# A change to a kernel

A Trainium2 kernel in Tile for eight cores. Each change is traced through the code before it is run; then its result is given, and at the end why.

## The inputs

From the reference program:

~~~python
kernel_name = 'mk_conv_seq_d2_conv_nchw128_168794'
~~~

The reference program's inputs, by name, type and shape, before any split over the cores:

~~~text
x: bfloat16 [4, 128, 64, 64]
L0_conv_g_w: bfloat16 [64, 128]
L0_conv_g_b: bfloat16 [64]
L0_conv_theta_w: bfloat16 [64, 128]
L0_conv_theta_b: bfloat16 [64]
L0_conv_phi_w: bfloat16 [64, 128]
L0_conv_phi_b: bfloat16 [64]
L0_conv_W_w: bfloat16 [128, 64]
L0_conv_W_b: bfloat16 [128]
L1_conv_Wq: bfloat16 [128, 128]
L1_conv_bq: bfloat16 [128]
L1_conv_Wk: bfloat16 [128, 128]
L1_conv_bk: bfloat16 [128]
L1_conv_Wv: bfloat16 [128, 128]
L1_conv_bv: bfloat16 [128]
~~~

## The kernel

This version passes the check below.

~~~python
import concourse.bass as bass
import concourse.tile as tile
from concourse import mybir
from concourse.libnrt import (
    TRN2_NUM_CORES_PER_NODE,
    PhysicalAddress,
    get_dma_mask_from_physical,
    logical_to_physical_core_id,
)
import numpy as np
import ml_dtypes
BF = mybir.dt.bfloat16
F32 = mybir.dt.float32
ALU = mybir.AluOpType
ACTF = mybir.ActivationFunctionType
ET = mybir.EngineType
NODE = TRN2_NUM_CORES_PER_NODE
def input_shard_spec():
    return {}
def _same_map():
    a = [logical_to_physical_core_id(l, 0, trn_type="TRN2") for l in range(NODE)]
    b = [logical_to_physical_core_id(l, 1, trn_type="TRN2") for l in range(NODE)]
    return a == b
def _peer(arm, rank):
    lg = arm.logical - arm.logical % 8 + rank
    ph = logical_to_physical_core_id(lg, arm.node_id_4 & 1, trn_type="TRN2")
    pa = PhysicalAddress.from_phys(ph)
    return pa.rid, pa.pnc, get_dma_mask_from_physical(arm.pa.phys, ph)
def kernel(tc: tile.TileContext, ins: dict, outs: list) -> None:
    nc = tc.nc
    from contextlib import ExitStack
    with ExitStack() as st:
        _body(tc, nc, ins, outs[0], st)
def _body(tc, nc, ins, out, st):
    cst = st.enter_context(tc.sbuf_pool(name="cst", bufs=1))
    ppool = st.enter_context(tc.sbuf_pool(name="pp", bufs=6))
    wk = st.enter_context(tc.sbuf_pool(name="wk", bufs=2))
    ps_pool = st.enter_context(tc.psum_pool(name="ps", bufs=3))
    acc_pool = st.enter_context(tc.psum_pool(name="acc", bufs=1))
    def T(shape, dt, name):
        return cst.tile(shape, dt, name=name)
    idt = nc.inline_tensor(np.eye(128, dtype=ml_dtypes.bfloat16), name="idt")
    ident = T([128, 128], BF, "ident")
    wnat = T([128, 3, 128], BF, "wnat")
    wn0 = T([64, 3, 128], BF, "wn0")
    wwn = T([128, 128], BF, "wwn")
    warm = T([128, 512], BF, "warm")
    nc.vector.memset(warm[:], 1.0)
    nc.gpsimd.dma_start(out=wn0[:, 0, :], in_=ins["L0_conv_theta_w"][:, :])
    nc.gpsimd.dma_start(out=wn0[:, 1, :], in_=ins["L0_conv_phi_w"][:, :])
    nc.scalar.dma_start(out=ident[:], in_=idt[:, :])
    pid = nc.sync.partition_id()
    xv = ins["x"].rearrange("b c (h y) w -> c b h (y w)", h=2)
    b_, h_ = pid // 2, pid % 2
    o_ = 1 - h_
    xo0 = T([128, 512], BF, "xo0")
    xoR = T([128, 3, 512], BF, "xoR")
    xtA = T([128, 4, 512], BF, "xtA")
    def ldx(dst, hh, a, n):
        nc.sync.dma_start(out=dst.rearrange("p (a b t) -> p a b t", a=1, b=1),
                          in_=xv[:, bass.ds(b_, 1), bass.ds(hh, 1), a:a + n])
    ldx(xo0[:], h_, 0, 512)
    ldx(xoR[:].rearrange("p a t -> p (a t)"), h_, 512, 1536)
    ldx(xtA[:].rearrange("p a t -> p (a t)"), o_, 0, 2048)
    xo = [xo0[:]] + [xoR[:, j, :] for j in range(3)]
    xs = xo + [xtA[:, j, :] for j in range(4)]
    thb = T([128, 1], BF, "thb")
    gb = T([128, 2], BF, "gb")
    wb = T([128, 1], BF, "wb")
    bq = T([128, 1], BF, "bq")
    bv = T([128, 1], BF, "bv")
    def col(name):
        return ins[name].rearrange("(p o) -> p o", o=1)
    nc.scalar.dma_start(out=thb[0:64, :], in_=col("L0_conv_theta_b"))
    nc.scalar.dma_start(out=thb[64:128, :], in_=col("L0_conv_theta_b"))
    nc.scalar.dma_start(out=wn0[:, 2, :], in_=ins["L0_conv_g_w"][:, :])
    g = [T([128, 4, 66], BF, f"g{j}") for j in range(8)]
    v = [T([128, 4, 130], BF, f"v{j}") for j in range(8)]
    for j in range(8):
        nc.gpsimd.memset(g[j][:, :, 64:66], 1.0)
    nc.gpsimd.memset(gb[:], 0.0)
    for j in range(8):
        nc.gpsimd.memset(v[j][:, :, 128:130], 1.0)
    nc.sync.dma_start(out=wwn[:, 0:64], in_=ins["L0_conv_W_w"][:, :])
    nc.sync.dma_start(out=wwn[:, 64:128], in_=ins["L0_conv_W_w"][:, :])
    nc.sync.dma_start(out=wnat[:, 0, :], in_=ins["L1_conv_Wq"][:, :])
    nc.sync.dma_start(out=wnat[:, 1, :], in_=ins["L1_conv_Wv"][:, :])
    nc.sync.dma_start(out=wnat[:, 2, :], in_=ins["L1_conv_Wk"][:, :])
    nc.sync.dma_start(out=gb[0:64, 0:1], in_=col("L0_conv_g_b"))
    nc.sync.dma_start(out=wb[:], in_=col("L0_conv_W_b"))
    nc.sync.dma_start(out=bq[:], in_=col("L1_conv_bq"))
    nc.sync.dma_start(out=bv[:], in_=col("L1_conv_bv"))
    ones = T([128, 2], BF, "ones")
    nc.vector.memset(ones[:], 1.0)
    NB = 8
    x1o = [T([128, 512], BF, f"x1o{j}") for j in range(4)]
    x1t = [T([128, 512], BF, f"x1t{j}") for j in range(4)]
    W8 = [256] * (NB - 1) + [260]
    rbuf = [T([128, 8, W8[j]], BF, f"rbuf{j}") for j in range(NB)]
    stat = rbuf[NB - 1][:, :, 256:260]
    for j in range(NB):
        nc.gpsimd.memset(rbuf[j][:].rearrange("p a t -> p (a t)").bitcast(F32), 0.0)
    nc.gpsimd.memset(stat, 1.0)
    coll = st.enter_context(
        tc.collective(
            replica_groups=[list(range(8))],
            shared_outs=[t[:] for t in x1t + rbuf + v[4:]],
            sems=4 + NB,
        )
    )
    arms = NODE if _same_map() else 4 * NODE
    def bits(m):
        return bin(m).count("1")
    def send_x1(j):
        for arm in tc.SwitchCoreId([ET.Pool], n=arms):
            r = arm.logical % 8
            rid, pnc, mask = _peer(arm, r ^ 1)
            coll.remote_dma_fused([
                bass.RemoteDMATransfer(
                    dma_engine_mask=mask, srcs=[x1o[j][:]],
                    dsts=[bass.Dst(x1t[j][:], rid=rid, pnc=pnc, write_sem=coll.sems[j].sem)],
                ),
            ])
            coll.remote_dma_fused([
                bass.RemoteDMATransfer(
                    dma_engine_mask=mask, srcs=[v[j][:]],
                    dsts=[bass.Dst(v[4 + j][:], rid=rid, pnc=pnc, write_sem=coll.sems[j].sem)],
                ),
            ])
            coll.wait_inc(coll.sems[j], 2 * bits(mask), acquire=[x1t[j][:], v[4 + j][:]])
    def send_out(j):
        for arm in tc.SwitchCoreId([ET.Pool], n=arms):
            r = arm.logical % 8
            if r:
                rid, pnc, mask = _peer(arm, 0)
                coll.remote_dma_fused([
                    bass.RemoteDMATransfer(
                        dma_engine_mask=mask, srcs=[rbuf[j][:, 0, :]],
                        dsts=[bass.Dst(rbuf[j][:, r, :], rid=rid, pnc=pnc, write_sem=coll.sems[4 + j].sem)],
                    )
                ])
            else:
                me = arm.pa.phys
                lg0 = arm.logical
                tot = 0
                for o in range(1, 8):
                    po = logical_to_physical_core_id(lg0 + o, arm.node_id_4 & 1, trn_type="TRN2")
                    tot += bits(get_dma_mask_from_physical(po, me))
                coll.wait_inc(coll.sems[4 + j], tot, acquire=[rbuf[j][:]])
    def PS(name):
        return ps_pool.tile([128, 1024], F32, name="ps", tag="ps")
    def AB(k):
        return acc_pool.tile([128, 512], F32, name=f"acc{k}", tag=f"acc{k}")
    wT = T([128, 3, 128], BF, "wT")
    wT1 = T([128, 2, 128], BF, "wT1")
    wwT = T([128, 2, 128], BF, "wwT")
    wbt = T([128, 1], F32, "wbt")
    ksc = T([128, 1], F32, "ksc")
    bqf = T([128, 1], F32, "bqf")
    thf = T([128, 1], F32, "thf")
    bvf = T([128, 1], F32, "bvf")
    def warmup(n):
        p = AB(0)
        for k in range(n):
            nc.tensor.matmul(p[:], warm[:, 0:128], warm[:], start=True, stop=True)
    def prep0():
        warmup(6)
        pw = [ps_pool.tile([128, 16, 128], BF, name="pw", tag="ps") for _ in range(2)]
        for k in range(2):
            for d in range(2):
                nc.tensor.transpose(pw[k][:, 0, d * 64:d * 64 + 64], wn0[:, k, :], ident[0:64, 0:64])
        nc.vector.tensor_copy(wT[:, 0, :], pw[0][:, 0, :])
        nc.scalar.copy(wT[:, 1, :], pw[1][:, 0, :])
        nc.vector.tensor_copy(thf[:], thb[:])
        warmup(2)
    def prep_g():
        pg = ps_pool.tile([128, 16, 128], BF, name="pg", tag="ps")
        nc.tensor.transpose(pg[:, 0, 0:64], wn0[:, 2, :], ident[0:64, 0:64])
        nc.vector.tensor_copy(wT[:, 2, 0:64], pg[:, 0, 0:64])
    def prep1():
        pw2 = ps_pool.tile([128, 16, 128], BF, name="pw2", tag="ps")
        for k in range(2):
            nc.tensor.transpose(pw2[:, k, :], wnat[:, k, :], ident[:])
        nc.tensor.transpose(pw2[:, 2, :], wwn[:], ident[:])
        nc.vector.memset(wwT[:], 0.0)
        nc.vector.tensor_copy(wT1[:], pw2[:, 0:2, :])
        nc.vector.tensor_copy(wwT[0:64, 0, :], pw2[0:64, 2, :])
        nc.vector.tensor_copy(wwT[64:128, 1, :], pw2[64:128, 2, :])
    def prep2():
        pw3 = PS("pw3")
        nc.tensor.matmul(pw3[:, 0:2], wwT[:, 0, :], gb[:], start=True, stop=False, skip_group_check=True)
        nc.tensor.matmul(pw3[:, 4:6], wnat[:, 2, :], ones[:], start=False, stop=True, skip_group_check=True)
        nc.vector.tensor_scalar(wbt[:], pw3[:, 0:1], wb[:], None, op0=ALU.add)
        nc.vector.tensor_scalar(ksc[:], pw3[:, 4:5], float(128.0 ** -0.5), None, op0=ALU.mult)
        nc.vector.tensor_copy(bqf[:], bq[:])
        nc.vector.tensor_copy(bvf[:], bv[:])
    th = [T([128, 512], BF, f"th{j}") for j in range(4)]
    ph = [T([128, 512], BF, f"ph{j}") for j in range(8)]
    q1 = [T([128, 512], BF, f"q1{j}") for j in range(4)]
    x1s = x1o + x1t
    def first():
        for h in range(2):
            p = PS("p")
            c = slice(h * 256, h * 256 + 256)
            nc.tensor.matmul(p[:, 0:256], wT[:, 0, :], xo[0][:, c], start=True, stop=True)
            nc.tensor.matmul(p[:, 512:768], wT[:, 1, :], xo[0][:, c], start=True, stop=True)
            if h == 0:
                nc.vector.tensor_scalar(th[0][:, c], p[:, 0:256], thb[:], None, op0=ALU.add)
                nc.vector.tensor_copy(ph[0][:, c], p[:, 512:768])
            else:
                nc.scalar.activation(th[0][:, c], p[:, 0:256], ACTF.Identity, bias=thf[:])
                nc.scalar.copy(ph[0][:, c], p[:, 512:768])
    def proj_theta(j):
        p = PS("p")
        nc.tensor.matmul(p[:, 0:512], wT[:, 0, :], xo[j], start=True, stop=True)
        nc.vector.tensor_scalar(th[j][:], p[:, 0:512], thb[:], None, op0=ALU.add)
    def proj_kv(j, phi=True):
        p = PS("p")
        if phi:
            nc.tensor.matmul(p[:, 0:512], wT[:, 1, :], xs[j], start=True, stop=True)
        for k in range(4):
            nc.tensor.matmul(p[:, 512 + 64 * k:576 + 64 * k], xs[j][:, k * 128:(k + 1) * 128],
                             wT[:, 2, 0:64], start=(k == 0), stop=(k == 3), skip_group_check=True)
        if phi:
            nc.vector.tensor_copy(ph[j][:], p[:, 0:512])
        nc.vector.tensor_copy(g[j][:, :, 0:64], p[:, 512:768].rearrange("p (k i) -> p k i", k=4))
    G = []
    seg_first, seg_last, seg_kind, bank = set(), set(), {}, {}
    l0n = [0] * 4
    def A(n, qb):
        for _ in range(n):
            G.append(("0", qb, l0n[qb]))
            l0n[qb] += 1
    nseg = {}
    seg_no = [0]
    fin = [False]
    def B(qq, *chs, start=True, end=True):
        for k, ch in enumerate(chs):
            i = len(G)
            G.append(("1", qq, ch))
            if k == 0 and start:
                seg_first.add(i)
                seg_no[0] += 1
            bank[i] = seg_no[0] % 2 if fin[0] and qq not in (2, 3) else 1
            if k == len(chs) - 1 and end:
                seg_last.add(i)
                seg_kind[i] = nseg.get(qq, 0)
                nseg[qq] = nseg.get(qq, 0) + 1
    for _ in range(4):
        A(2, 0); A(2, 1)
    A(8, 0); A(8, 1)
    A(6, 2); B(0, 0, 4); A(2, 2); B(1, 0, 4); A(2, 2); B(2, 0, 4, end=False); A(2, 2); B(2, 1, 5, start=False)
    A(2, 2); B(3, 0, 4, 1, 5); A(2, 2)
    A(6, 3); B(0, 1, 5); A(2, 3); B(1, 1, 5); A(2, 3)
    B(4, 0, 4, end=False); A(2, 3); B(4, 1, 5, 2, 6, start=False); A(2, 3); B(0, 2, 6)
    A(2, 3); B(5, 0, 4, 1, 5, 2, 6)
    fin[0] = True
    seg_no[0] = 1
    B(1, 2, 6); B(2, 2, 6); B(3, 2, 6); B(6, 0, 4, 1, 5, 2, 6, 3, 7)
    for qq in range(6):
        B(qq, 3, 7)
    B(7, 0, 4, 1, 5, 2, 6, 3, 7)
    NG = len(G)
    assert NG == 128 and l0n == [16] * 4
    cover = {}
    for k in G:
        assert k not in cover
        cover[k] = 1
    e0 = [G.index(("0", qb, 15)) for qb in range(4)]
    pst, pt, acc = {}, {}, {}
    part = {}
    done = set()
    def S(i):
        L, qb, c = G[i]
        p = PS("p")
        pst[i] = p
        if L == "0":
            ch, half = divmod(c, 2)
            for t in range(2):
                k = half * 2 + t
                lo = 64 * t
                nc.tensor.matmul(p[:, t * 512:(t + 1) * 512], ph[ch][lo:lo + 64, k * 128:(k + 1) * 128],
                                 th[qb][lo:lo + 64, :], start=True, stop=True)
        else:
            assert ("q", qb // 2) in done, (i, G[i])
            qs = q1[qb // 2][:, (qb % 2) * 256:(qb % 2) * 256 + 256]
            for k in range(4):
                nc.tensor.matmul(p[:, k * 256:(k + 1) * 256], x1s[c][:, k * 128:(k + 1) * 128], qs,
                                 start=(k % 2 == 0), stop=(k % 2 == 1), skip_group_check=True)
    def EXP(i):
        pt[i] = ppool.tile([128, 1024], BF, name="pt", tag="pt")
        nc.scalar.activation(pt[i][:], pst.pop(i)[:], ACTF.Exp)
    def PV(i):
        L, qb, c = G[i]
        p = pt.pop(i)
        if L == "0":
            if c == 0:
                acc["0", qb] = AB(1 if qb == 1 else 0)
            a = acc["0", qb]
            ch, half = divmod(c, 2)
            for t in range(2):
                k = half * 2 + t
                for s in range(4):
                    nc.tensor.matmul(a[:, s * 128:s * 128 + 65], p[:, t * 512 + s * 128:t * 512 + (s + 1) * 128],
                                     g[ch][:, k, 0:65], start=(c == 0 and t == 0 and s == 0),
                                     stop=(c == 15 and t == 1), skip_group_check=True)
        else:
            assert ("v", c) in done, (i, G[i])
            f, l = i in seg_first, i in seg_last
            if f:
                acc["1", qb] = AB(bank[i])
            a = acc["1", qb]
            for k in range(4):
                for s in range(2):
                    nc.tensor.matmul(a[:, s * 256:s * 256 + 129], p[:, k * 256 + s * 128:k * 256 + (s + 1) * 128],
                                     v[c][:, k, 0:129], start=(f and k == 0 and s == 0),
                                     stop=(l and k == 3), skip_group_check=True)
            if l:
                seg_end(qb, seg_kind[i], nseg[qb])
    rstat = T([128, 32], F32, "rstat")
    ysb, yT = {}, {}
    def TB(qb, bf=False):
        if qb == 0:
            return ps_pool.tile([128, 16, 128], BF, name="ptr", tag="ps") if bf else PS("p")
        k = 0 if qb == 3 else 1
        return acc_pool.tile([128, 8, 128], BF, name="ptr", tag=f"acc{k}") if bf else AB(k)
    def l0_norm(qb):
        a = acc["0", qb][:].rearrange("p (s e) -> p s e", s=4)
        rc = rstat[:, 4 * qb:4 * qb + 4].unsqueeze(2)
        nc.vector.reciprocal(rc, a[:, :, 64:65])
        y = wk.tile([128, 4, 64], BF, name="y", tag="y")
        nc.vector.tensor_tensor(y[:], a[:, :, 0:64], rc.to_broadcast([128, 4, 64]), op=ALU.mult)
        ysb[qb] = y
    def l0_tr(qb):
        p = TB(qb, True)
        y = ysb.pop(qb)
        for s in range(2):
            nc.tensor.transpose(p[:, s, :], y[:, 2 * s:2 * s + 2, :].rearrange("p a i -> p (a i)"), ident[:])
        t = wk.tile([128, 2, 128], BF, name="yT", tag="yT")
        nc.vector.tensor_copy(t[:], p[:, 0:2, :])
        yT[qb] = t
    def l0_w(qb):
        p = TB(qb)
        t = yT.pop(qb)
        for s in range(4):
            nc.tensor.matmul(p[:, s * 128:(s + 1) * 128], wwT[:, s % 2, :], t[:, s // 2, :],
                             start=(s == 0), stop=(s == 3), skip_group_check=True)
        nc.vector.scalar_tensor_tensor(x1o[qb][:], p[:, 0:512], wbt[:], xo[qb], op0=ALU.add, op1=ALU.add)
    def l1_q(qb):
        p = TB(qb)
        nc.tensor.matmul(p[:, 0:512], wT1[:, 0, :], x1o[qb][:], start=True, stop=True)
        nc.vector.tensor_scalar(q1[qb][:], p[:, 0:512], bqf[:], ksc[:], op0=ALU.add, op1=ALU.mult)
        done.add(("q", qb))
    def l1_v(ch):
        p = TB(ch)
        for k in range(4):
            nc.tensor.matmul(p[:, 128 * k:128 * k + 128], x1s[ch][:, k * 128:(k + 1) * 128],
                             wT1[:, 1, :], start=(k == 0), stop=(k == 3), skip_group_check=True)
        nc.vector.tensor_copy(v[ch][:, :, 0:128], p[:, 0:512].rearrange("p (k i) -> p k i", k=4))
        send_x1(ch)
        done.add(("v", ch))
        done.add(("v", ch + 4))
    osb = {}
    order = []
    def seg_end(qq, k, n):
        a = acc["1", qq][:].rearrange("p (s e) -> p s e", s=2)[:, :, 0:129]
        if k < n - 1:
            if k == 0:
                part[qq] = T([128, 2, 129], F32, f"part{qq}")
                nc.vector.tensor_copy(part[qq][:], a)
            else:
                nc.vector.tensor_tensor(part[qq][:], a, part[qq][:], op=ALU.add)
            return
        o = wk.tile([128, 2, 128], BF, name="o", tag="o")
        if qq == 7:
            rc = wk.tile([128, 2], F32, name="rc", tag="rc")
            nc.vector.reciprocal(rc[:].unsqueeze(2), a[:, :, 128:129])
            nc.vector.tensor_scalar(o[:, 0, :], a[:, 0, 0:128], rc[:, 0:1], None, op0=ALU.mult)
            nc.scalar.activation(o[:, 1, :], a[:, 1, 0:128], ACTF.Identity, scale=rc[:, 1:2])
            nc.vector.tensor_copy(stat[:, 0, 1:3].unsqueeze(2), a[:, :, 128:129])
            osb[qq] = o
            return
        if k:
            t = part[qq][:]
            nc.vector.tensor_tensor(t, a, t, op=ALU.add)
            a = t
        rc = rstat[:, 16 + 2 * qq:18 + 2 * qq].unsqueeze(2)
        nc.vector.reciprocal(rc, a[:, :, 128:129])
        nc.vector.tensor_tensor(o[:], a[:, :, 0:128], rc.to_broadcast([128, 2, 128]), op=ALU.mult)
        osb[qq] = o
        order.append(qq)
    ov = out.rearrange("b c (h q y) w -> q c b h (y w)", h=2, q=NB)
    def early_stat():
        c1 = wk.tile([128, 30], F32, name="c1", tag="c1")
        nc.vector.tensor_scalar(c1[:], rstat[:, 0:30], 1e-25, None, op0=ALU.is_ge)
        c2 = wk.tile([128, 30], F32, name="c2", tag="c2")
        nc.vector.scalar_tensor_tensor(c2[:], rstat[:, 0:30], 1e25, c1[:], op0=ALU.is_le, op1=ALU.mult)
        nc.vector.tensor_reduce(stat[:, 0, 0:1], c2[:], mybir.AxisListType.X, op=ALU.min)
    lastp = []
    def pre_last():
        for s in range(2):
            p = PS("p")
            nc.tensor.matmul(p[:, 0:128], ident[:], x1o[3][:, 256 + s * 128:384 + s * 128], start=True, stop=False)
            lastp.append(p)
    def l1_out(qq):
        if qq == 7:
            o = osb.pop(qq)
            for s in range(2):
                nc.tensor.matmul(lastp[s][:, 0:128], o[:, s, :], ident[:], start=False, stop=True)
            nc.scalar.activation(rbuf[qq][:, 0, 0:128], lastp[0][:, 0:128], ACTF.Identity, bias=bvf[:])
            nc.vector.tensor_scalar(rbuf[qq][:, 0, 128:256], lastp[1][:, 0:128], bvf[:], None, op0=ALU.add)
        else:
            p = ps_pool.tile([128, 16, 128], BF, name="ptr", tag="ps")
            o = osb.pop(qq)
            for s in range(2):
                nc.tensor.transpose(p[:, s, :], o[:, s, :], ident[:])
            nc.vector.scalar_tensor_tensor(rbuf[qq][:, 0, :], p[:, 0:2, :].rearrange("p s q -> p (s q)"), bv[:],
                                           x1o[qq // 2][:, (qq % 2) * 256:(qq % 2) * 256 + 256],
                                           op0=ALU.add, op1=ALU.add)
        send_out(qq)
        rv = rbuf[qq][:].rearrange("p (b h) t -> p h b t", b=4)
        for h in range(2):
            eng = nc.scalar if qq == 7 and h else nc.sync
            eng.dma_start(out=ov[qq][:, :, h, :], in_=rv[:, h, :, 0:256])
    tasks = {}
    def at(step, fn, *a):
        tasks.setdefault(step, []).append((fn, a))
    for c, step in ((1, -1), (2, 3), (3, 7), (4, 9), (5, 11), (6, 13), (7, 15)):
        at(step, proj_kv, c)
    at(17, prep1)
    at(19, prep2)
    at(21, proj_theta, 2)
    at(23, proj_theta, 3)
    for qb in range(4):
        e = e0[qb] + 1
        at(e, l0_norm, qb)
        at(e + 1, l0_tr, qb)
        at(e + 2, l0_w, qb)
        at(e + 3, l1_q, qb)
        at(e + 4, l1_v, qb)
    LA = 2
    with tc.manual_schedule(engines={ET.PE, ET.Activation, ET.DVE}):
        prep0()
        first()
        ns = 0
        pend, pend2 = [], []
        for i in range(-LA, NG):
            while ns < NG and (ns <= i + LA or (ns <= i + LA + 1 and ns and G[ns][0] == "0" and G[ns][2] % 2)):
                S(ns)
                EXP(ns)
                ns += 1
            if i == -LA:
                prep_g()
                proj_theta(1)
            if i == -LA + 1:
                proj_kv(0, False)
            for fn, a in tasks.pop(i, []):
                fn(*a)
            if i == NG - 1:
                for qq in pend2 + pend:
                    l1_out(qq)
                pend2, pend = [], []
                early_stat()
                pre_last()
            if i >= 0:
                PV(i)
                for qq in pend2:
                    l1_out(qq)
                pend2, pend = pend, list(order)
                order.clear()
        l1_out(7)
        assert not tasks and not order
~~~

## The check

Each version is built for the chip and then run in the instruction-level simulator with its race detector on. The run must end, and the outputs must be finite and agree with the reference within bounds. A version can fail by a data race, a semaphore race, a deadlock, NaN or inf, wrong values, a read of memory that it has not written, or a refusal by the build. The simulator fills memory that was never written with NaN and refuses most reads of bytes that still belong to an earlier tile. Tile gives a tile its slot at its first write; tiles of one tag take their slots in the order in which the code first writes them, while other ready work may be reordered; a deadlock over slots is found when the kernel is built.

## Change 1, to the kernel above

~~~diff
--- before.py
+++ after.py
@@ -241,7 +241,7 @@
             if k == 0 and start:
                 seg_first.add(i)
                 seg_no[0] += 1
-            bank[i] = seg_no[0] % 2 if fin[0] and qq not in (2, 3) else 1
+            bank[i] = seg_no[0] % 2 if fin[0] and qq not in (1, 2, 3) else 1
             if k == len(chs) - 1 and end:
                 seg_last.add(i)
                 seg_kind[i] = nseg.get(qq, 0)
@@ -249,11 +249,11 @@
     for _ in range(4):
         A(2, 0); A(2, 1)
     A(8, 0); A(8, 1)
-    A(6, 2); B(0, 0, 4); A(2, 2); B(1, 0, 4); A(2, 2); B(2, 0, 4, end=False); A(2, 2); B(2, 1, 5, start=False)
-    A(2, 2); B(3, 0, 4, 1, 5); A(2, 2)
-    A(6, 3); B(0, 1, 5); A(2, 3); B(1, 1, 5); A(2, 3)
-    B(4, 0, 4, end=False); A(2, 3); B(4, 1, 5, 2, 6, start=False); A(2, 3); B(0, 2, 6)
-    A(2, 3); B(5, 0, 4, 1, 5, 2, 6)
+    A(2, 2); B(0, 0, 4); A(2, 2); B(1, 0, 4); A(2, 2); B(2, 0, 4, end=False); A(2, 2); B(2, 1, 5, start=False)
+    A(2, 2); B(3, 0, 4, end=False); A(2, 2); B(3, 1, 5, start=False); A(4, 2)
+    A(2, 3); B(0, 1, 5); A(2, 3); B(1, 1, 5); A(2, 3); B(4, 0, 4, end=False); A(2, 3); B(4, 1, 5, start=False, end=False)
+    A(2, 3); B(4, 2, 6, start=False); A(2, 3); B(5, 0, 4, 1, 5, end=False)
+    A(2, 3); B(5, 2, 6, start=False); A(2, 3); B(0, 2, 6)
     fin[0] = True
     seg_no[0] = 1
     B(1, 2, 6); B(2, 2, 6); B(3, 2, 6); B(6, 0, 4, 1, 5, 2, 6, 3, 7)
@@ -433,11 +433,12 @@
     at(23, proj_theta, 3)
     for qb in range(4):
         e = e0[qb] + 1
+        d = (1, 4, 5, 8) if qb in (1, 2) else (1, 2, 3, 4)
         at(e, l0_norm, qb)
-        at(e + 1, l0_tr, qb)
-        at(e + 2, l0_w, qb)
-        at(e + 3, l1_q, qb)
-        at(e + 4, l1_v, qb)
+        at(e + d[0], l0_tr, qb)
+        at(e + d[1], l0_w, qb)
+        at(e + d[2], l1_q, qb)
+        at(e + d[3], l1_v, qb)
     LA = 2
     with tc.manual_schedule(engines={ET.PE, ET.Activation, ET.DVE}):
         prep0()
~~~

### Trace

1. The diff, in order.
 - `bank[i]`: qq 1 joins 2 and 3 as always bank 1 (PSUM tags acc0/acc1, bufs=1 each).
 - The G list: the middle A/B order changes; B(3), B(4) and B(5) are split by `end=False`/`start=False`. Touches acc0/acc1, pst/pt order and the asserts.
 - Task offsets: `d` is (1,4,5,8) for qb 1 and 2, else (1,2,3,4). Moves l0_w, l1_q and l1_v, hence x1o, q1, v, send_x1 and the acc1 tiles of `TB`.

2. New G indices; B(qq, c, c') gives one entry per chunk.
 - 0-15 alternate qb 0 and 1; 16-23 are qb0, 24-31 qb1.
 - qb2: 32,33, 36,37, 40,41, 44,45, 48,49, 52,53, 56-59, which is 16.
 - Between them: B0(0,4) 34,35; B1(0,4) 38,39; B2(0,4) 42,43; B2(1,5) 46,47; B3(0,4) 50,51; B3(1,5) 54,55.
 - qb3: 60,61, 64,65, 68,69, 72,73, 76,77, 80,81, 86,87, 90,91, which is 16.
 - Between: B0(1,5) 62,63; B1(1,5) 66,67; B4 70,71, 74,75, 78,79; B5 82-85, 88,89; B0(2,6) 92,93.
 - Tail: B1 94,95; B2 96,97; B3 98,99; B6 100-107; qq 0..5 with (3,7) 108-119; B7 120-127.

 NG = 128 and each l0n is 16. Every qq receives chunks 0..7 once, so `assert k not in cover` and `assert NG == 128` hold.

3. Task steps. e0 = 23, 31, 59, 91, so e = 24, 32, 60, 92.
 - qb0: norm 24, tr 25, w 26, q 27, v 28.
 - qb1: norm 32, tr 33, w 36, q 37, v 40.
 - qb2: norm 60, tr 61, w 64, q 65, v 68.
 - qb3: norm 92, tr 93, w 94, q 95, v 96.

 All are below 128, so `assert not tasks` is met.

4. Does an S read q1 too early? S of an L1 entry n is issued at step n-2, before that step's tasks (the extra lookahead needs `G[ns][0] == "0"`).
 - qq 0/1: first entry 34 at step 32, q at 27.
 - qq 2: entry 42 at step 40, q(1) at 37.
 - qq 4: entry 70 at step 68, q(2) at 65.
 - qq 6: entry 100 at step 98, q(3) at 95.

 The q assert holds four times, with three steps at the least.

5. Does an S read x1o or x1t before it is traced as written? Chunk 0/4 first at entries 34,35 (steps 32,33); send_x1(0) is at 28. Chunk 1 at entry 46 (step 44), written at 36; chunk 5 at 47 (step 45), acquired by `coll.wait_inc(... acquire=[x1t[j][:], v[4 + j][:]])` at step 40. Chunks 2/6 at 78,79 (76,77) against w 64 and send 68. Chunks 3/7 at 106,107 (104,105) against w 94 and send 96. PV's `("v", c)` assert compares 34/28, 46/40, 78/68 and 106/96. Every producer is traced before its reader, so Tile sees a RAW edge.

6. acc1 with one slot: is a new tile first written while an older one still has later accessors? Under manual_schedule PE, ACT and DVE keep code order, so this would be a deadlock where such an accessor is a later matmul on PE, behind the blocked write, as in an open segment. The owners by step are:
 - L0 qb1 from PV(2) to l0_norm at 32.
 - l0_tr(1) 33; B0 34-35, ended by `seg_end` at 35; l0_w(1) 36, tasks preceding PV; l1_q(1) 37; B1 38-39; l1_v(1) 40.
 - B2 42-47; B3 50-55.
 - l0_tr(2) 61; B0 62-63; l0_w(2) 64; l1_q(2) 65; B1 66-67; l1_v(2) 68.
 - B4 70-79; B5 82-89; B0 92-93.

 The long open segments B2, B3, B4 and B5 contain no qb1 or qb2 task step. The offsets 1,4,5,8 land exactly in the gaps. No interval overlaps another.

7. After `fin`, seg_no starts at 1. B1 is number 2, now bank 1 (94-95). B2 is 3, B3 is 4, both bank 1 (96-97, 98-99). B6 is 5, bank 1 (100-107). B0 is 6, bank 0 (108-109). B1, B2, B3 are 7 to 9, bank 1. B4 is 10, bank 0; B5 is 11, bank 1; B7 is 12, bank 0. Segments are sequential, so neither tag overlaps.

8. acc0: warmup, then L0 qb0 0 to 24; L0 qb2 from PV(32) to l0_norm at 60, a task running before PV(60) opens qb3; qb3 until norm 92; TB(3) at 93, 94, 95, 96; B0 at 108. Would B1 at 94-95 have landed on the l0_w(3)/l1_q(3) tiles? It is in bank 1 by the changed condition, so the tags are separate; even on bank 0 it would alternate with them rather than overlap, each being drained within its task.

9. Accumulation flags in split segments. B4's middle call has `start=False, end=False`: no seg_first, no seg_last, and PV takes the stored `acc["1", qb]`. Only entry 70 has start at k=0, s=0; entries 71 to 79 accumulate. The Trainium skill's PSUM page says a `first_mm` matmul clears the written-bits of the bank it writes and a later write without it overwrites where the bit is clear; the s=1 columns at 256 are thereby overwritten once and then added. The qb3 matmuls in between write acc0, another bank, so they clear nothing. B2, B3 and B5 behave alike.

10. `seg_end` counts: qq0 4 segments, qq1 4, qq2 3, qq3 3, qq4 2, qq5 2, qq6 1, qq7 1. `nseg[qb]` is complete before any PV; k=0 copies into part, later ones add, and the last normalises. Chunk coverage is complete, so sums are unchanged.

11. Other pools. pt: at most entries i to i+3 are live before PV(i), four of 6 slots. ps: each S is followed at once by its EXP, and TB(0) tiles are drained in their own task. yT(1) lives 33 to 36 and yT(2) 61 to 64, one of two slots. o: qq6 ends at 107 and is consumed after PV(109), in the same step that allocates qq0's, hence two live in two slots; the final order of 100-127 is not edited.

12. Cross-core waits. S(35) on PE waits for the peer's send_x1(0), which depends on the peer's step 28; S(47) at step 45 waits for the peer's step 40. The peer's step 40 has behind it only S entries up to about 43, needing no more than send 0. Sends stay in order 0,1,2,3 on Pool with their own semaphore each, so no cycle and no shared count arises.

13. New operands: none; no shape changes and no SBUF added. `d` is a Python local.

14. Weighing. The riskiest new access is the acc1 tile of l0_w(1)/l1_v(1) placed between the B segments; it closes because B0 ends at 35, B1 at 39 and B2 starts at 42. No fault was found on any path; the forecast is that the version passes.

Verdict before the run: it passes the check (chance of passing: 94 in 100).

### Result

The version passed the check.

## Why change 1 passed

A near version deadlocked:

~~~text
concourse.bass_interp.DeadlockException: Deadlock detected!
Tile acc0_6392 (needed by I-6393, InstMatmult from kernel.py::351) is waiting for a slot of tag 'acc0' (without tag= or offset=, a tile's tag is its name) of pool 'acc' (bufs=1); all of that tag's slots are held by acc0_6376.
If the tiles on a line above must be live at the same time, raise bufs= for their tag or give some of them another tag.
Core 0, ins I-6394, InstTensorScalarPtr from kernel.py::352 deadlocked waiting for instruction I-6393, InstMatmult from kernel.py::351 to complete in instruction I-6394
[cut]
~~~

From that version to this one:

~~~diff
--- before.py
+++ after.py
@@ -242,5 +242,5 @@
                 seg_first.add(i)
                 seg_no[0] += 1
-            bank[i] = seg_no[0] % 2 if fin[0] and qq not in (2, 3) else 1
+            bank[i] = seg_no[0] % 2 if fin[0] and qq not in (1, 2, 3) else 1
             if k == len(chs) - 1 and end:
                 seg_last.add(i)
~~~

The place that could most easily have broken is acc0 just after the tail begins. That tag has one slot (`bufs=1`), and `TB` gives the qb3 tasks acc0. In the new order qb3's last entry is 91, so `l0_norm`, `l0_tr`, `l0_w`, `l1_q` and `l1_v` run at steps 92 to 96. The first tail segment, B(1, 2, 6), covers entries 94 and 95 with `seg_no` 2. Under the old condition its bank is 0. PV(94) would then open acc0 and PV(95) close it, while `l1_q(3)`, a task that runs before PV(95), asks for the same slot.

The near version kept that condition. Its message shows a matmul waiting for acc0, held by another acc0 tile, and a tensor_scalar behind it. Counted from the diff's line numbers, 351 and 352 are the matmul and the `tensor_scalar` of `l1_q`, and `TB` gives acc0 to qb 3 alone, so the waiter is `l1_q(3)`; the one acc0 tile that the code leaves open at that point is B1's. The cycle follows from the code: PE keeps code order under `manual_schedule`, and PV(95) comes after the blocked matmul.

`qq not in (1, 2, 3)` puts this segment on acc1, free since B0 ended at 93, so both proceed. In the kernel before the change qb3 ended at entry 87 and its tasks at step 92, which protected the old condition.

The trace in hindsight. The forecast was right. Step 8 decided it by the separate tags, with step 6 for acc1. Its fallback is false: "even on bank 0 it would alternate with them rather than overlap". B1's tile would be held from PV(94) to PV(95), and `l1_q(3)` at step 95 comes between; the near version's deadlock fits that. Step 12's "up to about 43" is off by one: at step 40 the loop issues S up to 42, since 43 is an L1 entry; its conclusion stands. The result settles the slot order of acc0 and acc1 and the cross-core order in the simulator; a run on a chip is not run.

To carry over. When a reordering moves the last entry of a block whose follow-up tasks use a one-slot PSUM tag, recompute those task steps and check that no multi-entry segment on the same tag is open at any of them.
